# A change to a kernel

A Trainium2 kernel in Tile for eight cores. Each change is traced through the code before it is run; then its result is given, and at the end why.

## The inputs

From the reference program:

~~~python
kernel_name = 'mk_conv_preact_d2_conv_nchw256_d268d0'
~~~

The reference program's inputs, by name, type and shape, before any split over the cores:

~~~text
x: bfloat16 [32, 256, 32, 32]
L0_conv_weight: bfloat16 [256, 256, 3, 3]
L0_conv_bias: bfloat16 [256]
L1_conv_w1: bfloat16 [64, 256]
L1_conv_bn_gamma: bfloat16 [64]
L1_conv_bn_beta: bfloat16 [64]
L1_conv_bn_mean: bfloat16 [64]
L1_conv_bn_var: bfloat16 [64]
L1_conv_w2: bfloat16 [784, 64]
L1_conv_b2: bfloat16 [784]
~~~

## The kernel

This version passes the check below.

~~~python
import numpy as np
import concourse.bass as bass
from concourse import mybir
from concourse import replica_groups as RG
from concourse.dve_ops import TENSOR_ADD_SAT
from concourse.libnrt import PhysicalAddress
BF = mybir.dt.bfloat16
F16 = mybir.dt.float16
F32 = mybir.dt.float32
AF = mybir.ActivationFunctionType
ALU = mybir.AluOpType
NI = 4
HW = 1024
RB, CB = 11, 4
NW = RB * CB
PS = 24
Q = 126
FMAX = 65504.0
def input_shard_spec():
    return {"x": (("core_a", "core_b", "hbm"), None, None, None)}
def weave(*streams):
    steps = [(p, n, g) for n, (g, ps) in enumerate(st for st in streams if st) for p in ps]
    for _, _, g in sorted(steps, key=lambda e: (e[0], e[1])):
        next(g, None)
def kernel(tc, ins, outs):
    nc = tc.nc
    out = outs[0]
    x = ins["x"]
    gmat = np.zeros((128, 128), np.float32)
    for c in range(128):
        gmat[c, (c // 8) * 8:(c // 8) * 8 + 8] = 1.0 / 8.0
    par = (np.arange(128) // 16) % 2
    const = np.concatenate([gmat, (par == 0)[:, None], (par == 1)[:, None], np.eye(128)], axis=1).astype(np.float32)
    const_d = nc.inline_tensor(const)
    with tc.tile_pool(name="land", bufs=1, space=bass.MemoryType.DRAM) as dpool, \
            tc.sbuf_pool(name="persist", bufs=1) as pp, \
            tc.sbuf_pool(name="work", bufs=2) as wk, \
            tc.psum_pool(name="ps_cv", bufs=2) as ps_cv, \
            tc.psum_pool(name="ps_gen", bufs=4) as ps_gen, \
            tc.psum_pool(name="ps_c", bufs=1) as ps_c:
        land = [dpool.tile([8, 256, HW], BF, name=f"land{i}") for i in range(NI)]
        xt = [pp.tile([128, 2, HW], BF, name=f"x{i}") for i in range(NI)]
        with tc.collective(replica_groups=[list(range(8))], shared_outs=[l[:] for l in land], sems=2 * NI + 2) as cc:
            def xload(i):
                nc.scalar.dma_start(out=xt[i][:], in_=x[i].rearrange("(h c) y w -> c h (y w)", h=2))
            cst = pp.tile([128, 258], F32, name="cst")
            wpool_cm = tc.sbuf_pool(name="wload", bufs=1)
            wpool = wpool_cm.__enter__()
            wraw = [wpool.tile([128, 2304], BF, name=f"wraw{i}") for i in range(2)]
            wq = [wpool.tile([128, 2304], F16, name=f"wq{i}") for i in range(2)]
            wv = ins["L0_conv_weight"]
            for h in range(2):
                nc.sync.dma_start(out=xt[0][:, h, :], in_=x[0, 128 * h:128 * h + 128].rearrange("c y w -> c (y w)"))
            nc.scalar.dma_start(out=cst[:], in_=const_d[:])
            for oh in range(2):
                nc.sync.dma_start(out=wraw[oh][:], in_=wv[oh * 128:(oh + 1) * 128].rearrange("o c i j -> o (c i j)"))
            w1raw = pp.tile([128, 256], BF, name="w1raw")
            w2raw = pp.tile([98, 8, 128], BF, name="w2raw")
            b2raw = pp.tile([16, 49], BF, name="b2raw")
            cbb = pp.tile([128, 2], BF, name="cbb")
            bnb = pp.tile([128, 4], BF, name="bnb")
            ae = [pp.tile([128, 2, 34, 2, 17], F16, name=f"ae{i}") for i in range(2)]
            V = [pp.tile([128, 2, 4, 34, 16], F16, name=f"V{i}") for i in range(2)]
            zpad = [pp.tile([128, 2, CB, 39, 14], BF, name=f"zpad{i}") for i in range(2)]
            yt = [pp.tile([128, CB, 33, 8], BF, name=f"yt{i}") for i in range(2)]
            wp = pp.tile([128, 16, 168], BF, name="wp")
            bp = pp.tile([16, 168], BF, name="bp")
            xw = [pp.tile([128, 3, 4, CB, 128], BF, name=f"xw{k}") for k in range(2)]
            with nc.allow_non_contiguous_dma(reason="small parameter loads"):
                nc.sync.dma_start(out=cbb[:], in_=ins["L0_conv_bias"].rearrange("(h c) -> c h", h=2))
                for d in range(2):
                    nc.sync.dma_start(out=w2raw[:, :, 64 * d:64 * d + 64],
                                      in_=ins["L1_conv_w2"].rearrange("(t r) o -> r t o", r=98))
                    nc.sync.dma_start(out=w1raw[64 * d:64 * d + 64, :], in_=ins["L1_conv_w1"][:, :])
                for d in range(2):
                    for n, nm in enumerate(("bn_gamma", "bn_beta", "bn_mean", "bn_var")):
                        nc.sync.dma_start(out=bnb[64 * d:64 * d + 64, n:n + 1],
                                          in_=ins["L1_conv_" + nm].rearrange("(c o) -> c o", o=1))
                nc.sync.dma_start(out=b2raw[:], in_=ins["L1_conv_b2"].rearrange("(g k) -> g k", g=16))
            for k in range(2):
                for r in (0, 33):
                    nc.gpsimd.memset(ae[k][:, :, r], 0.0)
                nc.gpsimd.memset(ae[k][:, :, 1:33, 1, 0:1], 0.0)
                nc.gpsimd.memset(ae[k][:, :, 1:33, 0, 0:1], 0.0)
                nc.gpsimd.memset(ae[k][:, :, 1:33, :, 16:17], 0.0)
            nc.gpsimd.memset(wp[:], 0.0)
            nc.gpsimd.memset(bp[:], 0.0)
            for k in range(2):
                for h in range(2):
                    nc.gpsimd.memset(zpad[k][:, h, :, 0:3], 0.0)
                    nc.gpsimd.memset(zpad[k][:, h, :, 35:39], 0.0)
                    nc.gpsimd.memset(zpad[k][:, h, 0, 3:35, 0:3], 0.0)
                    nc.gpsimd.memset(zpad[k][:, h, 3, 3:35, 11:14], 0.0)
                nc.gpsimd.memset(yt[k][:, :, 32, :], 0.0)
                nc.gpsimd.memset(xw[k][64:128, 1, 3], 0.0)
            gm = cst[:, 0:128]
            m0, m1 = cst[:, 128:129], cst[:, 129:130]
            idf = cst[:, 130:258]
            warmw = pp.tile([128, 512], BF, name="warmw")
            nc.vector.memset(warmw[:], 0.0)
            eps = pp.tile([128, 2], F32, name="eps")
            nc.vector.memset(eps[:, 0:1], 1e-5)
            nc.vector.memset(eps[:, 1:2], 0.25e-5)
            warm = pp.tile([128, 1], F32, name="warm")
            nc.scalar.activation(warm[:], eps[:, 0:1], AF.Sqrt)
            ident = pp.tile([128, 128], BF, name="ident")
            nc.vector.tensor_copy(ident[:], idf)
            idq = {}
            for v in (0.5, 0.25, -0.25):
                idq[v] = pp.tile([128, 128], F16, name=f"idq{len(idq)}")
                nc.vector.tensor_scalar(idq[v][:], idf, v, None, ALU.mult)
            cbias = pp.tile([128, 2], F32, name="cbias")
            def stats(src, tag, var_scale, eps_col, sc):
                st = wk.tile([128, 2, 2, 6], F32, name="st" + tag)
                mv = wk.tile([128, 2, 2], F32, name="mv" + tag)
                for h in range(2):
                    for k in range(2):
                        nc.vector.bn_stats(st[:, h, k, :], src[:, h, 512 * k:512 * k + 512])
                    yield
                for h in range(2):
                    nc.vector.bn_aggr(mv[:, h, :], st[:, h, :, :])
                sq = wk.tile([128, 2], F32, name="sq" + tag)
                nc.vector.tensor_tensor(sq[:], mv[:, :, 0], mv[:, :, 0], ALU.mult)
                nc.vector.tensor_tensor(mv[:, :, 1], mv[:, :, 1], sq[:], ALU.add)
                yield
                ps = ps_gen.tile([128, 512], F32, name="gen")
                nc.tensor.matmul(ps[:, 0:4], gm, mv[:].rearrange("p h s -> p (h s)"), start=True, stop=True)
                yield
                gv = wk.tile([128, 2, 2], F32, name="gv" + tag)
                nc.vector.tensor_copy(gv[:].rearrange("p h s -> p (h s)"), ps[:, 0:4])
                nc.vector.tensor_tensor(sq[:], gv[:, :, 0], gv[:, :, 0], ALU.mult)
                nc.vector.tensor_tensor(sq[:], gv[:, :, 1], sq[:], ALU.subtract)
                nc.vector.tensor_scalar(sq[:], sq[:], 0.0, None, ALU.max)
                nc.scalar.activation(sq[:], sq[:], AF.Sqrt, bias=eps[:, eps_col:eps_col + 1], scale=var_scale)
                yield
                nc.vector.reciprocal(sc[:, :, 0], sq[:])
                nc.vector.scalar_tensor_tensor(sc[:, :, 1], gv[:, :, 0], -1.0, sc[:, :, 0], ALU.mult, ALU.mult)
                yield
            U = [pp.tile([128, 24, 128], F16, name=f"U{oh}") for oh in range(2)]
            TAPS = (((0, 0.5),), ((0, 0.25), (1, 0.25), (2, 0.25)), ((0, 0.25), (1, -0.25), (2, 0.25)), ((2, 0.5),))
            combos = [(k, ch, i) for k in range(4) for ch in range(2) for i in range(3)]
            def clip_steps(oh):
                for q in range(2):
                    sl = slice(1152 * q, 1152 * q + 1152)
                    nc.vector.tensor_scalar(wq[oh][:, sl], wraw[oh][:, sl], FMAX, -FMAX, ALU.min, ALU.max)
            def prep_conv_w(oh):
                wvw = wq[oh][:].rearrange("o (c t) -> o c t", t=9)
                for n0 in range(0, 24, 4):
                    ps = ps_gen.tile([128, 4, 128], F32, name="gen")
                    for u in range(4):
                        k, ch, i = combos[n0 + u]
                        for m, (j, v) in enumerate(TAPS[k]):
                            nc.tensor.matmul(ps[:, u, :], wvw[:, ch * 128:ch * 128 + 128, 3 * i + j], idq[v][:],
                                             start=(m == 0), stop=(m == len(TAPS[k]) - 1))
                    if (n0 // 4) % 2:
                        nc.vector.tensor_copy(U[oh][:, n0:n0 + 4, :], ps[:])
                    else:
                        nc.scalar.copy(U[oh][:, n0:n0 + 4, :], ps[:])
                    yield
            w1T = pp.tile([128, 2, 128], BF, name="w1T")
            bnsc = pp.tile([128, 2], F32, name="bnsc")
            ab = pp.tile([Q, 16, PS], BF, name="ab")
            def prep_involution():
                ps = ps_gen.tile([128, 4, 256], BF, name="gen")
                for h in range(2):
                    nc.tensor.transpose(ps[:, 0, h * 128:h * 128 + 128], w1raw[:, h * 128:h * 128 + 128], ident[:])
                nc.vector.tensor_copy(w1T[:].rearrange("p h o -> p (h o)"), ps[:, 0, :])
                yield
                ps = ps_gen.tile([128, 1024], BF, name="gen")
                for t in range(8):
                    nc.tensor.transpose(ps[:, 98 * t:98 * t + 98], w2raw[:, t, :], ident[0:98, 0:98])
                nc.vector.tensor_copy(wp[:].rearrange("p g (a b) -> p g a b", b=14)[:, :, 2:9, 7:14],
                                      ps[:, 0:784].rearrange("p (g i j) -> p g i j", g=16, i=7))
                nc.vector.tensor_copy(bp[:].rearrange("p (a b) -> p a b", b=14)[:, 2:9, 7:14],
                                      b2raw[:].rearrange("g (i j) -> g i j", i=7))
                yield
                ps = ps_gen.tile([128, 512], F32, name="gen")
                for r in range(3):
                    for s in range(8):
                        off = 14 * (2 - r) + 7 - s
                        nc.tensor.matmul(ps[0:Q, (r * 8 + s) * 16:(r * 8 + s) * 16 + 16],
                                         bp[:, off:off + Q], ident[0:16, 0:16], start=True, stop=True)
                nc.vector.tensor_copy(ab[:].rearrange("p g s -> p s g"), ps[0:Q, 0:384].rearrange("p (s g) -> p s g", g=16))
                bnf = pp.tile([128, 4], F32, name="bnf")
                nc.vector.tensor_copy(bnf[:], bnb[:])
                sd = pp.tile([128, 2], F32, name="sd")
                nc.scalar.activation(sd[:, 0:1], bnf[:, 3:4], AF.Sqrt, bias=eps[:, 0:1])
                nc.vector.reciprocal(sd[:, 1:2], sd[:, 0:1])
                nc.vector.tensor_tensor(bnsc[:, 0:1], bnf[:, 0:1], sd[:, 1:2], ALU.mult)
                nc.vector.tensor_tensor(sd[:, 0:1], bnf[:, 2:3], bnsc[:, 0:1], ALU.mult)
                nc.vector.tensor_tensor(bnsc[:, 1:2], bnf[:, 1:2], sd[:, 0:1], ALU.subtract)
                yield
            xbs = {}
            def pre_steps(i):
                X = xt[i]
                e = ae[i % 2]
                sc = wk.tile([128, 2, 2], F32, name="sca")
                yield from stats(X, "a", 0.25, 1, sc)
                for h in range(2):
                    xr = X[:, h, :].rearrange("p (y w e) -> p y w e", y=32, e=2)
                    for par_ in range(2):
                        o = e[:, h, 1:33, 1 - par_, par_:par_ + 16]
                        nc.scalar.activation(o, xr[:, :, :, par_], AF.Identity, bias=sc[:, h, 1:2], scale=sc[:, h, 0:1])
                yield
                E0, E1 = e[:, :, :, 0, 0:16], e[:, :, :, 0, 1:17]
                O0, O1 = e[:, :, :, 1, 0:16], e[:, :, :, 1, 1:17]
                for k, (a, b, op) in enumerate(((E0, E1, ALU.subtract), (O0, E1, ALU.add), (E1, O0, ALU.subtract), (O1, O0, ALU.subtract))):
                    eng = nc.vector if k < (3 if i == 0 else 2) else nc.gpsimd
                    eng.tensor_tensor(V[i % 2][:, :, k], a, b, op)
                yield
                xb = wk.tile([128, 2, HW], F32, name="xb")
                xbs[i] = xb
                for h in range(2):
                    nc.scalar.activation(xb[:, h, :], X[:, h, :], AF.Identity, bias=cbias[:, h:h + 1])
                yield
            def w16(a):
                return a.rearrange("p (a b) -> p a b", a=16)
            def conv_steps(i, oh):
                X = xt[i]
                v = V[i % 2]
                def finish(rh, bank, c1, t):
                    u = wk.tile([128, 256], F32, name="u")
                    q = wk.tile([128, 16, 16, 2], F16, name="q")
                    nc.vector.custom_op(TENSOR_ADD_SAT, out=q[:, :, :, 0], in0=w16(t[:]), in1=w16(bank[1][:, 0, :]), s0=FMAX, s1=-FMAX)
                    nc.vector.tensor_tensor(u[:], c1[:], bank[1][:, 0, :], ALU.subtract)
                    nc.vector.custom_op(TENSOR_ADD_SAT, out=q[:, :, :, 1], in0=w16(u[:]), in1=w16(bank[1][:, 1, :]), s0=FMAX, s1=-FMAX)
                    sl = slice(512 * rh, 512 * rh + 512)
                    nc.gpsimd.tensor_tensor(X[:, oh, sl], q[:].rearrange("p a b c -> p (a b c)"), xbs[i][:, oh, sl], ALU.add)
                todo = None
                for rh in range(2):
                    bank = [ps_cv.tile([128, 2, 256], F32, name="cv") for _ in range(2)]
                    for b in range(2):
                        for k in (2 * b, 2 * b + 1):
                            for n in range(6):
                                ch, ti = divmod(n, 3)
                                nc.tensor.matmul(bank[b][:, k % 2, :], U[oh][:, 6 * k + n, :],
                                                 v[:, ch, k, 16 * rh + ti:16 * rh + ti + 16, :],
                                                 start=(n == 0), stop=(n == 5))
                        if b == 0:
                            if todo:
                                finish(*todo)
                        else:
                            c1 = wk.tile([128, 256], F32, name="c1")
                            t = wk.tile([128, 256], F32, name="t")
                            nc.scalar.copy(c1[:], bank[0][:, 1, :])
                            nc.vector.tensor_tensor(t[:], bank[0][:, 0, :], c1[:], ALU.add)
                            todo = (rh, bank, c1, t)
                        yield
                finish(*todo)
                yield
            def mid_steps(i):
                X = xt[i]
                zp = zpad[i % 2]
                y = yt[i % 2]
                sc = wk.tile([128, 2, 2], F32, name="scb")
                yield from stats(X, "b", 1.0, 0, sc)
                for hh in range(2):
                    xr = X[:, hh, :].rearrange("p (y w) -> p y w", y=32)
                    for cb in range(CB):
                        lo, hi = max(0, 8 * cb - 3), min(32, 8 * cb + 11)
                        o = zp[:, hh, cb, 3:35, lo - 8 * cb + 3:hi - 8 * cb + 3]
                        eng = nc.gpsimd if (hh == 1 and i > 0) else nc.vector
                        eng.tensor_scalar(o, xr[:, :, lo:hi], sc[:, hh, 0:1], sc[:, hh, 1:2], ALU.mult, ALU.add)
                yield
                for rh in range(2):
                    ps = ps_gen.tile([128, 512], F32, name="gen")
                    for hh in range(2):
                        nc.tensor.matmul(ps[:], w1T[:, hh, :], zp[:, hh, :, 3 + 16 * rh:19 + 16 * rh, 3:11],
                                         start=(hh == 0), stop=(hh == 1))
                    nc.scalar.activation(y[:, :, 16 * rh:16 * rh + 16, :], ps[:].rearrange("p (c y w) -> p c y w", c=CB, y=16),
                                         AF.Relu, bias=bnsc[:, 1:2], scale=bnsc[:, 0:1])
                    yield
            def win_steps(i, h, xwt):
                zp = zpad[i % 2]
                for bp2 in range(2):
                    px = ps_gen.tile([128, 2, CB, 128], BF, name="gen")
                    for u in range(2):
                        blk = 2 * bp2 + u
                        for cb in range(CB):
                            nc.tensor.transpose(px[0:Q, u, cb, :], zp[:, h, cb, 9 * blk:9 * blk + 9, :].rearrange("p a b -> p (a b)"), ident[:])
                    yield
                    nc.vector.tensor_copy(xwt[0:Q, 0, 2 * bp2:2 * bp2 + 2], px[0:Q])
                    if bp2 == 0:
                        yield
                nc.sync.dma_start(out=xwt[0:84, 1, 0:4], in_=xwt[42:126, 0, 0:4])
                nc.sync.dma_start(out=xwt[84:126, 1, 0:3], in_=xwt[0:42, 0, 1:4])
                nc.sync.dma_start(out=xwt[0:42, 2, 0:3], in_=xwt[84:126, 0, 0:3])
                nc.sync.dma_start(out=xwt[42:126, 2, 0:3], in_=xwt[0:84, 0, 1:4])
                yield
            def gen_steps(i, h, A, split):
                y = yt[i % 2]
                yv = y[:].rearrange("o cb (rb r) s -> o r s rb cb", r=3)
                Af = A[:].rearrange("q g s w -> q (g s) w")
                chunks = [(k, min(11, 192 - k)) for k in range(0, 192, 11)]
                for c0 in range(0, len(chunks), 4):
                    quad = chunks[c0:c0 + 4]
                    tiles = [ps_gen.tile([128, 11, NW], F32, name="gen") for _ in quad]
                    for p0 in range(0, len(quad), 2):
                        for j in range(11):
                            for u in range(2):
                                k0, n = quad[p0 + u]
                                if j >= n:
                                    continue
                                g, s = divmod(k0 + j, PS)
                                r, s = divmod(s, 8)
                                lo = 64 * u
                                off = 14 * (2 - r) + 7 - s
                                nc.tensor.matmul(tiles[p0 + u][:, j, :], wp[lo:lo + 64, 8 * h + g, off:off + 128],
                                                 yv[lo:lo + 64, r, s, :, :], start=True, stop=True)
                    for u, (k0, n) in enumerate(quad):
                        if split and u in (1, 3) and c0 in (0, 8, 12):
                            nc.vector.tensor_copy(Af[:, k0:k0 + n, :], tiles[u][0:Q, 0:n, :])
                        else:
                            nc.scalar.copy(Af[:, k0:k0 + n, :], tiles[u][0:Q, 0:n, :])
                    yield
            def con_steps(i, h, A, xwt):
                X = xt[i]
                for r0 in range(0, RB, 4):
                    rbs = range(r0, min(r0 + 4, RB))
                    pc = ps_c.tile([128, 2, 2, 8, 32], F32, name="pc")
                    for rb in rbs:
                        b, rr = divmod(rb - r0, 2)
                        for cb in range(CB):
                            w = rb * CB + cb
                            ops = [(pc[32 * t:32 * t + 32, b, :, 3 * rr:3 * rr + 3, 8 * cb:8 * cb + 8],
                                    xwt[0:Q, rb % 3, rb // 3, cb, 32 * t:32 * t + 32]) for t in range(4)]
                            for t, (o, l) in enumerate(ops):
                                nc.tensor.matmul(o, l, ab[:, 8 * h + 2 * t:8 * h + 2 * t + 2, :], start=True, stop=False,
                                                 tile_position=(0, 32 * t))
                            for t, (o, l) in enumerate(ops):
                                nc.tensor.matmul(o, l, A[:, 2 * t:2 * t + 2, :, w], start=False, stop=True,
                                                 tile_position=(0, 32 * t))
                    yield
                    tt = wk.tile([128, 2, 192], F32, name="tt")
                    pv = [pc[:, :, g2, 0:6, :].rearrange("p b r c -> p b (r c)") for g2 in range(2)]
                    if r0 + 4 <= RB:
                        pieces = [(slice(0, 2), 192, 96 * r0)]
                    else:
                        pieces = [(slice(0, 1), 192, 96 * r0), (slice(1, 2), 64, 96 * r0 + 192)]
                    for bs, n, px0 in pieces:
                        nb = bs.stop - bs.start
                        xs = X[:, h, px0:px0 + nb * n].rearrange("p (b n) -> p b n", b=nb)
                        nc.vector.scalar_tensor_tensor(tt[:, bs, 0:n], pv[0][:, bs, 0:n], m0, xs, ALU.mult, ALU.add)
                        nc.vector.scalar_tensor_tensor(xs, pv[1][:, bs, 0:n], m1, tt[:, bs, 0:n], ALU.mult, ALU.add)
                    yield
            ov = out.rearrange("(r i) c y w -> i r c (y w)", i=NI)
            def exchange(sends, collects):
                def cut(t, piece):
                    _, c0, cn, p0, pn, _ = piece
                    return t[c0:c0 + cn, p0:p0 + pn]
                def mine(piece):
                    i, c0, cn, p0, pn, _ = piece
                    if cn == 256:
                        return xt[i][:, :, p0:p0 + pn]
                    return xt[i][:, c0 // 128, p0:p0 + pn]
                def split(t, piece):
                    return t.rearrange("(h p) x -> p h x", h=2) if piece[2] == 256 else t
                for arm in tc.SwitchCoreId([mybir.EngineType.Pool], n=128):
                    r = arm.logical % 8
                    base = arm.logical - r
                    phys = [RG.logical_to_physical_core_id(base + c, 0) for c in range(8)]
                    pa = PhysicalAddress.from_phys(phys[0], node_id=0)
                    if r != 0:
                        mask = RG.get_dma_mask_from_physical(arm.pa.phys, phys[0])
                        for pc in sends:
                            cc.remote_dma(split(cut(land[pc[0]][r], pc), pc), mine(pc), remote_sem=cc.sems[pc[5]],
                                          pid=pa.pnc, routing_id=pa.rid, dma_engine_mask=mask)
                    else:
                        cc.wait_entry_barrier(synchronizes=[l[:] for l in land])
                        tot = sum(bin(RG.get_dma_mask_from_physical(phys[c], phys[0])).count("1") for c in range(1, 8))
                        for pc in sends:
                            nc.gpsimd.dma_start(split(cut(ov[pc[0], 0], pc), pc), mine(pc))
                        for pc in collects:
                            i, c0, cn, p0, pn, sm = pc
                            cc.wait_inc(cc.sems[sm], tot, acquire=[land[i][:, c0:c0 + cn, p0:p0 + pn]])
                            nc.gpsimd.dma_start(ov[i, 1:8, c0:c0 + cn, p0:p0 + pn], land[i][1:8, c0:c0 + cn, p0:p0 + pn])
            pieces = [(n // 2, 128 * (n % 2), 128, 0, HW, n) for n in range(2 * NI - 1)]
            last = [(NI - 1, 128, 128, 384 * k, min(384, HW - 384 * k), 2 * NI - 1 + k) for k in range(3)]
            def move(n):
                exchange([pieces[n]], [pieces[n - 1]] if n else [])
                yield
            apool_box = []
            def drain(g):
                for _ in g:
                    pass
            def warm_pe(n):
                ps = ps_gen.tile([128, 512], F32, name="gen")
                for _ in range(n):
                    nc.tensor.matmul(ps[:], warmw[:, 0:128], warmw[:], start=True, stop=True)
            def body():
                warm_pe(9)
                pre0 = pre_steps(0)
                next(pre0)
                next(pre0)
                clip_steps(0)
                next(pre0)
                next(pre0)
                next(pre0)
                next(pre0)
                next(pre0)
                weave((prep_conv_w(0), (1, 2, 3, 4, 5, 6)), (pre0, (3.5,)))
                xload(1)
                clip_steps(1)
                nc.vector.tensor_copy(cbias[:], cbb[:])
                next(pre0)
                pre1 = pre_steps(1)
                weave((conv_steps(0, 0), (0, 2, 4, 6, 8)), (prep_conv_w(1), (1, 1.5, 3, 3.5, 5, 5.5)),
                      (pre1, (4.2, 5.2, 6.1, 6.2, 7.8, 7.9)))
                xload(2)
                wpool_cm.__exit__(None, None, None)
                apool_box.append(tc.sbuf_pool(name="abuf", bufs=3, reuse_waits="tile"))
                apool = apool_box[0].__enter__()
                weave((conv_steps(0, 1), (0, 2, 4, 6, 8)), (pre1, (1.2, 3.2, 5.2)), (prep_involution(), (2.4, 4.4, 6.4)))
                xload(3)
                weave((conv_steps(1, 0), (0, 2, 4, 6, 8)), (mid_steps(0), (1.1, 1.2, 2.1, 2.2, 4.2, 4.3, 4.9, 8.2, 8.3)))
                prev = None
                for s in range(2 * NI):
                    i, h = divmod(s, 2)
                    A = apool.tile([Q, 8, PS, NW], BF, name="A")
                    unit = s + 3
                    cv = conv_steps(*divmod(unit, 2)) if unit < 2 * NI else None
                    pre = pre_steps(unit // 2 + 1) if (unit % 2 == 1 and unit // 2 + 1 < NI) else None
                    mid = mid_steps(i + 1) if (h == 1 and i + 1 < NI) else None
                    weave((gen_steps(i, h, A, s >= 5), (0, 2, 4, 6, 8)),
                          cv and (cv, (0.5, 2.5, 4.5, 6.5, 8.5)),
                          prev and (con_steps(*prev), (0.8, 1.5, 2.8, 3.5, 4.8, 5.5)),
                          (win_steps(i, h, xw[h]), (0.7, 1.6, 2.6, 3.2)),
                          pre and (pre, (0.2, 1.2, 1.4, 2.55, 3.3, 3.9, 4.2, 5.2, 7)),
                          mid and (mid, (0.2, 1.2, 1.4, 2.55, 3.3, 3.9, 4.2, 7.1, 7.2)),
                          s and (move(s - 1), (6,)))
                    prev = (i, h, A, xw[h])
                con = con_steps(*prev)
                for k in range(3):
                    next(con)
                    next(con)
                    exchange([last[k]], [last[k - 1]] if k else pieces[-1:])
                exchange([], [last[-1]])
            with tc.manual_schedule():
                body()
            apool_box[0].__exit__(None, None, None)
~~~

## The check

Each version is built for the chip and then run in the instruction-level simulator with its race detector on. The run must end, and the outputs must be finite and agree with the reference within bounds. A version can fail by a data race, a semaphore race, a deadlock, NaN or inf, wrong values, a read of memory that it has not written, or a refusal by the build. The simulator fills memory that was never written with NaN and refuses most reads of bytes that still belong to an earlier tile. Tile gives a tile its slot at its first write; tiles of one tag take their slots in the order in which the code first writes them, while other ready work may be reordered; a deadlock over slots is found when the kernel is built.

## Change 1, to the kernel above

~~~diff
--- before.py
+++ after.py
@@ -201,7 +201,7 @@
                     for par_ in range(2):
                         o = e[:, h, 1:33, 1 - par_, par_:par_ + 16]
                         nc.scalar.activation(o, xr[:, :, :, par_], AF.Identity, bias=sc[:, h, 1:2], scale=sc[:, h, 0:1])
-                yield
+                        yield
                 E0, E1 = e[:, :, :, 0, 0:16], e[:, :, :, 0, 1:17]
                 O0, O1 = e[:, :, :, 1, 0:16], e[:, :, :, 1, 1:17]
                 for k, (a, b, op) in enumerate(((E0, E1, ALU.subtract), (O0, E1, ALU.add), (E1, O0, ALU.subtract), (O1, O0, ALU.subtract))):
@@ -211,8 +211,8 @@
                 xb = wk.tile([128, 2, HW], F32, name="xb")
                 xbs[i] = xb
                 for h in range(2):
-                    nc.scalar.activation(xb[:, h, :], X[:, h, :], AF.Identity, bias=cbias[:, h:h + 1])
-                yield
+                    nc.gpsimd.tensor_scalar(xb[:, h, :], X[:, h, :], cbias[:, h:h + 1], None, ALU.add)
+                    yield
             def w16(a):
                 return a.rearrange("p (a b) -> p a b", a=16)
             def conv_steps(i, oh):
@@ -398,19 +398,18 @@
                 next(pre0)
                 next(pre0)
                 next(pre0)
-                weave((prep_conv_w(0), (1, 2, 3, 4, 5, 6)), (pre0, (3.5,)))
+                weave((prep_conv_w(0), (1, 2, 3, 4, 5, 6)), (pre0, (1.5, 2.5, 3.5, 3.6)))
                 xload(1)
                 clip_steps(1)
                 nc.vector.tensor_copy(cbias[:], cbb[:])
-                next(pre0)
                 pre1 = pre_steps(1)
                 weave((conv_steps(0, 0), (0, 2, 4, 6, 8)), (prep_conv_w(1), (1, 1.5, 3, 3.5, 5, 5.5)),
-                      (pre1, (4.2, 5.2, 6.1, 6.2, 7.8, 7.9)))
+                      (pre0, (1.1, 1.2)), (pre1, (4.2, 5.2, 6.1, 6.2, 7.8, 7.9)))
                 xload(2)
                 wpool_cm.__exit__(None, None, None)
                 apool_box.append(tc.sbuf_pool(name="abuf", bufs=3, reuse_waits="tile"))
                 apool = apool_box[0].__enter__()
-                weave((conv_steps(0, 1), (0, 2, 4, 6, 8)), (pre1, (1.2, 3.2, 5.2)), (prep_involution(), (2.4, 4.4, 6.4)))
+                weave((conv_steps(0, 1), (0, 2, 4, 6, 8)), (pre1, (1.2, 2.2, 3.2, 4.2, 5.2, 5.4, 5.6)), (prep_involution(), (2.4, 4.4, 6.4)))
                 xload(3)
                 weave((conv_steps(1, 0), (0, 2, 4, 6, 8)), (mid_steps(0), (1.1, 1.2, 2.1, 2.2, 4.2, 4.3, 4.9, 8.2, 8.3)))
                 prev = None
@@ -425,7 +424,7 @@
                           cv and (cv, (0.5, 2.5, 4.5, 6.5, 8.5)),
                           prev and (con_steps(*prev), (0.8, 1.5, 2.8, 3.5, 4.8, 5.5)),
                           (win_steps(i, h, xw[h]), (0.7, 1.6, 2.6, 3.2)),
-                          pre and (pre, (0.2, 1.2, 1.4, 2.55, 3.3, 3.9, 4.2, 5.2, 7)),
+                          pre and (pre, (0.2, 1.2, 1.4, 2.55, 3.3, 3.9, 4.2, 4.55, 6.2, 6.3, 6.55, 6.6, 6.7)),
                           mid and (mid, (0.2, 1.2, 1.4, 2.55, 3.3, 3.9, 4.2, 7.1, 7.2)),
                           s and (move(s - 1), (6,)))
                     prev = (i, h, A, xw[h])
@@ -435,6 +434,6 @@
                     next(con)
                     exchange([last[k]], [last[k - 1]] if k else pieces[-1:])
                 exchange([], [last[-1]])
-            with tc.manual_schedule():
+            with tc.manual_schedule(engines={mybir.EngineType.PE,mybir.EngineType.Pool,mybir.EngineType.SP}):
                 body()
             apool_box[0].__exit__(None, None, None)
~~~

### Trace

1. The hunks, in order.
   - `pre_steps`: the `yield` moves inside the `par_` loop, touching `ae[i % 2]`, `sc` and `X`.
   - `xb`: the ScalarE Identity with bias becomes `nc.gpsimd.tensor_scalar(... cbias[:, h:h + 1], None, ALU.add)` with a `yield` per half, touching tag `xb`, `X` and `cbias`.
   - Prologue: `pre0` gets four times (1.5, 2.5, 3.5, 3.6), the lone `next(pre0)` goes, and `(pre0, (1.1, 1.2))` joins the first conv weave.
   - Second conv weave: `pre1` gets seven times.
   - Main loop: `pre` gets thirteen times.
   - `tc.manual_schedule` is limited to PE, Pool and SP, so the hand order no longer covers ScalarE and VectorE.

2. Number of steps in the new `pre_steps`. `stats` yields twice in the `bn_stats` loop, then after `sq`, after the matmul, after the Sqrt and after the reciprocal: 6. The activations yield 4 times, the V block once and the xb loop twice. The total is 13; before it was 6 + 1 + 1 + 1 = 9.

3. Does a stream stop short of V or xb?
   - `pre0`: seven `next` calls run steps 1 to 7, so step 7 is now only h=0, par_=0. The weave runs steps 8, 9, 10 (the other three activations) and 11 (V, at 3.6). The next weave runs 12 and 13. Total 13.
   - `pre1`: six times in the first conv weave run `stats`. The seven in the second run four activations (1.2, 2.2, 3.2, 4.2), V (5.2) and xb (5.4, 5.6). Total 13.
   - Loop `pre`: 0.2, 1.2, 1.4, 2.55, 3.3, 3.9 for `stats`; 4.2, 4.55, 6.2, 6.3 for activations; 6.55 for V; 6.6 and 6.7 for xb. Total 13.

   No part is dropped.

4. Is V written before the conv reads it? `V[0]` for image 0 is issued at 3.6 of the first weave, and `conv_steps(0, 0)` starts in the next one. `V[1]` is issued at 5.2 of the `conv_steps(0, 1)` weave, and `conv_steps(1, 0)` comes later. At s=0, unit is 3: `conv_steps(1, 1)` reads `V[1]` while `pre_steps(2)` writes `ae[0]` and `V[0]`, whose image-0 readers were issued earlier. At s=2 the conv is image 2 on `V[0]`, and `pre_steps(3)` writes `V[1]`, last read by `conv_steps(1, 1)` at s=0. Image 3's conv begins at s=3. All four activations precede the V block in each stream, so E0, E1, O0 and O1 are complete, with borders from the memsets.

5. Does `finish` meet a missing `xbs[i]`? For image 0, `xbs[0] = xb` runs at 1.1. `conv_steps(0, 0)` runs its first `finish(*todo)` at 4, when b=0 of rh=1. Both halves are issued by 1.2, so the key exists and the half oh=0 has been written. The read of `X[:, h, :]` by xb also precedes the in-place `X[:, oh, sl]` write of `finish`. `cbias` is copied before `pre_steps(1)` is made, hence before 1.1. Image 1's xb is issued one weave before its conv, image 2's in s=0 before unit 4 at s=1, and image 3's in s=2 before unit 6 at s=3.

6. Slots of tag `xb`, bufs=2. xb 0 and xb 1 take the two slots. xb 2 is first written at 6.6 of s=0, after the last `finish` of `conv_steps(0, 1)`. xb 3 comes at s=2, after `conv_steps(1, 1)` of s=0. Every reader of the tile two back stands earlier in the code. Tag `sca` also has two slots: its first write is the reciprocal at step 6, and image 2's (3.9 of s=0) follows image 0's last activation.

7. Is the new Pool operand form legal? Input is bf16 SBUF, scalar is a [128, 1] fp32 SBUF pointer, output is fp32 SBUF; no PSUM is touched. `mid_steps` already gives GpSimd a `tensor_scalar` with pointer scalars, and `clip`/`idq` lines show the `None` second scalar. The result is bf16 plus fp32 kept in fp32, the same sum as Identity with bias.

8. The new neighbours on Pool are the `finish` adds, which read xb that Pool itself wrote. The Trainium skill's GPSIMD page warns that consecutive Pool instructions are no barrier between the eight cores. Here every operand keeps its partition, so core k reads only its own 16 partitions; Tile also orders tracked accesses. The hazard that the page describes needs data that another core wrote, and none occurs here.

9. Can Pool order now close a cycle across the cores? In s=2, V's two Pool pieces and xb move to 6.55 to 6.7, behind `move(1)` at 6, which on core 0 holds `wait_inc`. That wait needs sends from cores 1 to 7. The printed non-zero arm only issues `remote_dma`, with no `wait_inc`, so the senders proceed and core 0 resumes. At s=0 there is no `move`. The cost is stall time, not a circle.

10. What does freeing ScalarE and VectorE permit? PE keeps its order, so each `start=True` on `gen`, `cv` and `pc` stays where it was. The freed engines share only tracked tiles: Tile's history orders read-after-write, write-after-read and bank accesses. Custom ops, `bn_stats` and `bn_aggr` pass results through SBUF tiles, with no value carried in an engine's accumulator between instructions in this code. The `xload` DMAs on the scalar queue write separate `xt[i]`, so hoisting them overwrites nothing.

11. Can reordering deadlock over slots? A tag is first written in code order. The question is whether some tile's write precedes, in code, a reader of the tile whose slot it needs. For `cv`, rh=1's bank 0 follows the c1 and t reads of rh=0's bank 0, and its bank 1 follows `finish`. For `gen`, the four tiles of a `gen_steps` quad are read within that step. The stats tile lives from 2.55 to 3.3 and the win tiles from 0.7 to 1.6 and 2.6 to 3.2, with quads at 0, 2, 4, 6, 8 outside. The c1, t, u and q pairs are at most two deep. `A` has three slots and two live. So the earliest unissued instruction in code order always has its inputs and slot obtainable.

12. `wpool` space passes to `abuf`. Its readers, `clip_steps` on VectorE and `prep_conv_w` matmuls, are issued before the exit: `prep_conv_w(1)` gets six times for its six groups. With free engines the first `A` writes could become ready early, but `reuse_waits="tile"` ties them to the releases of the old tiles. How `manual_schedule` treats its `engines` argument is not printed; no printed line contradicts a per-engine reading.

13. Weighing: all step counts close at 13, producers precede consumers, and slots stay consistent with code order. The riskiest new access is Pool's xb write at 1.1 and 1.2 of the first conv weave; `finish` at time 4 reads it on the same partitions, and the earlier `cbias` copy closes its input. The remaining doubt lies in the partial manual schedule. The forecast is a pass.

Verdict before the run: it passes the check (chance of passing: 80 in 100).

### Result

The version passed the check.

## Why change 1 passed

A near version read memory that it had not written, or went out of bounds:

~~~text
concourse.bass_interp.WorkerFailure: Worker process crashed during simulation: 1 (exit code 1), 2 (exit code 1), 3 (exit code 1), 4 (exit code 1), 5 (exit code 1), 6 (exit code 1), 7 (exit code 1), 8 (exit code 1)
Worker 1 raised RuntimeError: Attempt to read data for sbuf tensor cbias_214 (id: 39) accessed memory that's uninitialized
(The other workers' errors are in this exception's `raised`, and on stderr.)
~~~

From that version to this one:

~~~diff
--- before.py
+++ after.py
@@ -399,5 +399,5 @@
                 next(pre0)
                 next(pre0)
-                weave((prep_conv_w(0), (1, 2, 3, 4, 5, 6)), (pre0, (1.5, 2.5, 3.5, 4.5, 4.6)))
+                weave((prep_conv_w(0), (1, 2, 3, 4, 5, 6)), (pre0, (1.5, 2.5, 3.5, 3.6)))
                 xload(1)
                 clip_steps(1)
~~~

The easiest place to break is the new Pool read of `cbias` in `nc.gpsimd.tensor_scalar(xb[:, h, :], X[:, h, :], cbias[:, h:h + 1], None, ALU.add)`. `cbias` has one writer, `nc.vector.tensor_copy(cbias[:], cbb[:])`, which the code places after the `prep_conv_w(0)` weave.

`pre_steps` now has 13 steps: 6 in `stats`, 4 activations, V, and 2 for xb. Seven `next(pre0)` calls precede the weave. The entry `(pre0, (1.5, 2.5, 3.5, 3.6))` runs steps 8 to 11, so `pre0` stops after V. Steps 12 and 13 run at `(1.1, 1.2)` of the next weave, after the copy.

The near version's entry `(1.5, 2.5, 3.5, 4.5, 4.6)` has five times. The fifth, at 4.6, is step 12, xb for h=0, traced ahead of the copy. The message names the tensor of that read: `cbias_214` "accessed memory that's uninitialized". The tool does not print the reading instruction, but the recount leaves only this one.

The deciding rule is that a read must be traced after its writer, since Tile derives the wait from earlier accesses and a later write gives none. In the kernel before the change, the lone `next(pre0)` stood after the copy.

On a chip. No chip run of this version is shown, and a pass in the simulator leaves that open.

The trace in hindsight. Right, by the right cause. Step 5 decided it: "`cbias` is copied before `pre_steps(1)` is made, hence before 1.1"; step 3's count of 11 at 3.6 supports it.

Step 7 is false in saying that the `clip` line shows the `None` second scalar: `clip_steps` passes `-FMAX` there. The `idq` line does pass `None`, so the point about the operand form keeps its support.

Step 9 is false where it takes `wait_inc` for a wait ("That wait needs sends from cores 1 to 7"): by default `wait_inc` executes nothing and holds no engine. The later `nc.gpsimd.dma_start` that reads `land`, named in `acquire=`, waits for the count. That no core waits on core 0 in a circle still stands.

Steps 10 to 12 rest partly on unprinted behaviour: what `engines=` frees and what `reuse_waits="tile"` ties. The pass shows only that neither broke this build and simulation.

To carry over. When a generator's yields are split and its call times rewritten, recount which step each call runs, and check that every operand newly read at that point, here `cbias`, is written earlier in the traced code.
